# A change to a kernel

A Trainium2 kernel in raw Bass. Each change is traced through the code before it is run; then its result is given, and at the end why.

## The inputs

The reference program's inputs, by name, type and shape:

~~~text
L0_attn_x: float32 [4, 256, 256]
L0_attn_w_qkv: float32 [256, 768]
L0_attn_q_scale: float32 [16]
L0_attn_k_scale: float32 [16]
L0_attn_norm1_w: float32 [256]
L0_attn_norm2_w: float32 [256]
L0_attn_gg_w1: float32 [256, 64]
L0_attn_gg_w2: float32 [64, 1]
L0_attn_w_o: float32 [256, 256]
L0_attn_mem_w1: float32 [256, 1024]
L0_attn_mem_w2: float32 [1024, 256]
L0_attn_ffn_w1: float32 [256, 682]
L0_attn_ffn_w3: float32 [256, 682]
L0_attn_ffn_w2: float32 [682, 256]
L0_ffn_W_up: float32 [256, 256]
L0_ffn_W_down: float32 [256, 256]
L0_ffn_W_gate: float32 [8, 256]
L0_ffn_W_expert: float32 [256, 256]
L1_attn_W_DKV_w: float32 [64, 256]
L1_attn_W_DKV_b: float32 [64]
L1_attn_W_UK_w: float32 [2048, 64]
L1_attn_W_UK_b: float32 [2048]
L1_attn_W_UV_w: float32 [2048, 64]
L1_attn_W_UV_b: float32 [2048]
L1_attn_W_KR_w: float32 [64, 128]
L1_attn_W_KR_b: float32 [64]
L1_attn_W_DQ_w: float32 [192, 256]
L1_attn_W_DQ_b: float32 [192]
L1_attn_W_UQ_w: float32 [2048, 192]
L1_attn_W_UQ_b: float32 [2048]
L1_attn_W_QR_w: float32 [64, 128]
L1_attn_W_QR_b: float32 [64]
L1_attn_W_O_w: float32 [256, 2048]
L1_attn_W_O_b: float32 [256]
L1_ffn_gate_w: float32 [16, 256]
L1_ffn_w1: float32 [16, 352, 256]
L1_ffn_w2: float32 [16, 256, 176]
L1_ffn_shared_w1: float32 [704, 256]
L1_ffn_shared_w2: float32 [256, 352]
~~~

## The kernel

This version passes the check below. Parts that the changes do not touch are left out, as marked.

~~~python
from contextlib import ExitStack
import numpy as np
import concourse.bass as bass
from concourse import mybir
F32 = mybir.dt.float32
R32 = mybir.dt.float32r
BF16 = mybir.dt.bfloat16
I32 = mybir.dt.int32
ALU = mybir.AluOpType
ACT = mybir.ActivationFunctionType
AX_X = mybir.AxisListType.X
T = 1024
NT = T // 128
SLOT = 832
NRAW = 3
NPART = 4
NMORE = 3
LAG = 5
NEG = -1.0e30
SM_OFF = {}
_at = 0
for _name, _n in (("ident", 128), ("cos", 32), ("sin", 32), ("qs", 16), ("ks", 16), ("dk", 2), ("dq", 2),
# ... lines 23 to 25 left out
SM_N = _at
CHUNKS = [("qkv0", 832, True), ("qkv1", 832, True)]
CHUNKS += [(f"fuse{h}", 642, False) for h in range(16)]
CHUNKS += [("wo", 512, True)]
CHUNKS += [(f"mem{j}", 512, True) for j in range(8)]
CHUNKS += [(f"ffn{j}", 768, True) for j in range(6)]
CHUNKS += [("up", 512, True), ("exp", 528, True), ("down", 512, True)]
CHUNKS += [("proj", 768, True)]
CHUNKS += [("gate", 32, True)]
CHUNKS += [(f"moe{j}", 768, True) for j in range(25)]
CH_OFF = {}
_at = 0
for _name, _n, _ in CHUNKS:
    CH_OFF[_name] = _at
    _at += _n
W_N = _at
class Engine:
    def __init__(self, sem):
        self.sem, self.count, self.todo, self.seen = sem, 0, [], {}
    def wait(self, *tokens):
        for sem, value in tokens:
            if self.seen.get(id(sem), 0) < value:
                self.seen[id(sem)] = value
                self.todo.append(lambda e, s=sem, v=value: e.wait_ge(s, v))
    def op(self, f, *tokens, signal=True):
        self.wait(*tokens)
        if signal:
            self.count += 1
            self.todo.append(lambda e: f(e).then_inc(self.sem, 1))
            return (self.sem, self.count)
        self.todo.append(f)
        return None
    def dma(self, out, in_, sem, value, *tokens):
        self.wait(*tokens)
        self.todo.append(lambda e: e.dma_start(out, in_).then_inc(sem, 16))
        return (sem, value)
    def play(self, e):
        for f in self.todo:
            f(e)
class Slot:
    def __init__(self, *parts):
        self.parts, self.free = parts, ()
class Ring:
    def __init__(self, slots):
        self.slots, self.at = slots, 0
    def take(self):
        s = self.slots[self.at % len(self.slots)]
        self.at += 1
        assert s.free is not None
        free, s.free = s.free, None
        return s, free
def build(nc, x, w, sm, sel, out):
    outer = ExitStack()
    with outer:
        def sb(name, shape, dt=F32, ctx=outer):
            return ctx.enter_context(nc.sbuf_tensor(name, shape, dt))
        def semaphore(name):
            return outer.enter_context(nc.semaphore(name))
        banks = [outer.enter_context(nc.psum_tensor(f"ps{i}", [128, 512], F32)) for i in range(8)]
        bank_free = [()] * 8
        def bank_ring(ids):
            r = Ring([Slot(banks[i]) for i in ids])
            for s, i in zip(r.slots, ids):
                s.free = bank_free[i]
            return r
        def ring_done(r, ids):
            for s, i in zip(r.slots, ids):
                bank_free[i] = s.free
        pe = Engine(semaphore("s_pe"))
        dve = Engine(semaphore("s_dve"))
        act = Engine(semaphore("s_act"))
        pool = Engine(semaphore("s_pool"))
        sp = Engine(semaphore("s_sp"))
        XO = sb("XO", [128, NT, 256])
        X1 = sb("X1", [128, NT, 256])
        NB = sb("NB", [128, NT, 256])
        AO = sb("AO", [128, NT, 256])
        AT = (sb("ATh", [128, 2, T], R32), sb("ATl", [128, 2, T], R32))
        BT = (sb("BTh", [128, 2, T], R32), sb("BTl", [128, 2, T], R32))
        SM = sb("SM", [128, SM_OFF["mask0"][0]])
        sm_ = lambda n: SM[:, SM_OFF[n][0]:SM_OFF[n][1]]
        ident = sm_("ident")
        raws = [(sb(f"wr{i}", [128, SLOT]), semaphore(f"s_w{i}")) for i in range(NRAW)]
        parts = [(sb(f"wh{i}", [128, SLOT], R32), sb(f"wl{i}", [128, SLOT], R32)) for i in range(NPART)]
        NTW = (sb("NTh", [128, 8, 256], R32), sb("NTl", [128, 8, 256], R32))
        MTW = (sb("MTh", [128, 2, 1024], R32), sb("MTl", [128, 2, 1024], R32))
        RTW = (sb("RTh", [128, 2, 16], R32), sb("RTl", [128, 2, 16], R32))
        bout = sb("bout", [128, 256])
        negh = sb("negh", [128, 128])
        st = sb("st", [128, NT, 6])
        mv = sb("mv", [128, NT, 2])
        ve = sb("ve", [128, NT])
        rs = sb("rs", [128, NT])
        r2 = sb("r2", [128, NT])
        v2 = sb("v2", [128, NT])
        s_in = semaphore("s_in")
        s_sm = semaphore("s_sm")
        s_out = semaphore("s_out")
        xv = x.rearrange("(t p) d -> p t d", p=128)
        s_x2 = semaphore("s_x2")
        n_early = SM_OFF["mask0"][0]
        t_x = [sp.dma(XO[:, 0:4, :], xv[:, 0:4, :], s_in, 16)]
        t_sm = sp.dma(SM[:, 0:n_early], sm[:, 0:n_early], s_sm, 16)
        index = {n: i for i, (n, _, _) in enumerate(CHUNKS)}
        loaded, raw_read, split_done, slot_of = {}, {}, {}, {}
        slots = [[b, (), len(CHUNKS)] for b in parts]
        def more_slots(bufs, last, token):
            slots.extend([b, token, index[last]] for b in bufs)
            pump()
        nxt = {"load": 0, "split": 0}
        def pump():
            going = True
            while going:
                going = False
                i = nxt["load"]
                if i < len(CHUNKS) and (i < NRAW or i - NRAW in raw_read):
                    name, n, _ = CHUNKS[i]
                    buf, sem = raws[i % NRAW]
                    free = (raw_read[i - NRAW],) if i >= NRAW else ()
                    loaded[i] = sp.dma(buf[:, 0:n], w[:, CH_OFF[name]:CH_OFF[name] + n], sem, 16 * (i // NRAW + 1), *free)
                    nxt["load"] += 1
                    going = True
                i = nxt["split"]
                while i < len(CHUNKS) and not CHUNKS[i][2]:
                    i += 1
                nxt["split"] = i
                if i < len(CHUNKS) and i in loaded:
                    open_ = [q for q in slots if q[1] is not None and i <= q[2]]
                    if open_:
                        slot = min(open_, key=lambda q: (q[2], q[3] if len(q) > 3 else 0))
                        n = CHUNKS[i][1]
                        raw, (hi, lo) = raws[i % NRAW][0], slot[0]
                        free, slot[1] = slot[1], None
                        slot_of[i] = slot
                        t = pool.op(lambda e, raw=raw, hi=hi, n=n: e.tensor_scalar(
                            hi[:, 0:n], raw[:, 0:n], 1.0, 0.0, ALU.mult, ALU.add), loaded[i], *free)
                        t = pool.op(lambda e, raw=raw, hi=hi, lo=lo, n=n: e.tensor_tensor(
                            lo[:, 0:n], raw[:, 0:n], hi[:, 0:n].bitcast(F32), ALU.subtract), t)
                        split_done[i] = raw_read[i] = t
                        nxt["split"] += 1
                        going = True
        def chunk(name):
            i = index[name]
            if CHUNKS[i][2]:
                hi, lo = slot_of[i][0]
                return hi, lo, split_done[i]
            return raws[i % NRAW][0], None, loaded[i]
        def chunk_done(name, token):
            i = index[name]
            if CHUNKS[i][2]:
                slot_of[i][1:] = [(token,), slot_of[i][2], i]
            else:
                raw_read[i] = token
            pump()
        t_negh = pool.op(lambda e: e.memset(negh[:, :], -0.5))
        pump()
        t_x.append(sp.dma(XO[:, 4:8, :], xv[:, 4:8, :], s_x2, 16))
        s_mk = semaphore("s_mk")
        masks = AO[:, :, :].rearrange("p t d -> p (t d)")[:, 0:896]
        t_mk = sp.dma(masks, sm[:, n_early:], s_mk, 16)
        def mm3(o, terms, *tokens, first=True, last=True, skip=False, signal=True):
            n = len(terms)
            pe.wait(*tokens)
            t = None
            for i, ((lh, ll), (rh, rl)) in enumerate(terms):
                for c, (a, b) in enumerate(((lh, rh), (lh, rl), (ll, rh))):
                    fin = i == n - 1 and c == 2
                    t = pe.op(lambda e, a=a, b=b, s=(first and i == 0 and c == 0), p=(last and fin):
                              e.matmul(o, a, b, start=s, stop=p, skip_group_check=skip), signal=fin and signal)
            return t
        def split_from(hi, lo, src, *tokens, scale=None):
            if scale is None:
                a = act.op(lambda e: e.copy(hi, src), *tokens)
                return dve.op(lambda e: e.tensor_tensor(lo, src, hi.bitcast(F32), ALU.subtract), a)
            a = act.op(lambda e: e.activation(hi, src, ACT.Copy, scale=scale), *tokens)
            return dve.op(lambda e: e.scalar_tensor_tensor(out=lo, in0=src, scalar=scale, in1=hi.bitcast(F32),
                                                           op0=ALU.mult, op1=ALU.subtract), a)
        def turn(src, dst, ring, half, ready, free=(), scale=None):
            done = []
            for k in range(2):
                s, fr = ring.take()
                b = s.parts[0]
                for c in range(4):
                    t = pe.op(lambda e, c=c, k=k, b=b: e.transpose(b[:, c * 128:(c + 1) * 128],
                              src[:, half * 4 + c, k * 128:(k + 1) * 128], ident), ready[c], t_sm, *fr,
                              signal=c == 3)
                sl = slice(half * 512, half * 512 + 512)
                t = split_from(dst[0][:, k, sl], dst[1][:, k, sl], b[:, :], t, *free,
                               scale=None if scale is None else scale[:, k:k + 1])
                s.free = (t,)
                done.append(t)
            return done[-1]
        def tilemean(src, half, ready, tiles=(0, 1, 2, 3)):
            for c in tiles:
                t = half * 4 + c
                a = dve.op(lambda e, t=t: e.bn_stats(st[:, t, :], src[:, t, :]), ready[c], signal=True)
                a = dve.op(lambda e, t=t: e.bn_aggr(mv[:, t, :], st[:, t, :]), a)
            return a
        def rsqrt_small(o, i, *tokens):
            n = i.shape[-1]
            return pool.op(lambda e: e.tensor_tensor(o, i, negh[:, 0:n], ALU.pow), t_negh, *tokens)
        def rsqrt_newton(y, v, hx, tmp, *tokens):
            dve.op(lambda e: e.tensor_scalar(hx, v, -0.5, None, ALU.mult), *tokens)
            d = dve.op(lambda e: e.tensor_scalar(y.bitcast(I32), v.bitcast(I32), -0.5, 1597463007.0, ALU.mult, ALU.add))
            for _ in range(3):
                d = dve.op(lambda e: e.tensor_tensor(tmp, y, y, ALU.mult), d)
                d = dve.op(lambda e: e.tensor_tensor(tmp, tmp, hx, ALU.mult), d)
                d = dve.op(lambda e: e.scalar_tensor_tensor(out=y, in0=tmp, scalar=1.5, in1=y, op0=ALU.add,
                                                            op1=ALU.mult), d)
            return d
        def layernorm(src, dst, half, ready, free=(), tiles=(0, 1, 2, 3)):
            return layernorm_apply(src, dst, half, layernorm_rstd(half, tilemean(src, half, ready, tiles)), free)
        def layernorm_rstd(half, a):
            hs = slice(half * 4, half * 4 + 4)
            a = dve.op(lambda e: e.tensor_scalar(ve[:, hs], mv[:, hs, 1], 1e-5, None, ALU.add), a)
            return rsqrt_small(rs[:, hs], ve[:, hs], a)
        def layernorm_apply(src, dst, half, p, free=()):
            out_ = []
            for c in range(4):
                t = half * 4 + c
                out_.append(dve.op(lambda e, t=t: e.tensor_scalar(dst[:, t, :], src[:, t, :], mv[:, t, 0:1],
                                   rs[:, t:t + 1], ALU.subtract, ALU.mult), p, *free))
            return out_
        l0 = ExitStack()
        VK = sb("VK", [128, NT, 16 * 33], ctx=l0)
        QKT = sb("QKT", [128, 4, T], ctx=l0)
        KB = [sb("KB0", [128, 8, 256], ctx=l0)]
        identb = sb("identb", [128, 128], BF16, ctx=l0)
        mb0 = sb("mb0", [128, 512], BF16, ctx=l0)
        mb1 = sb("mb1", [128, 384], BF16, ctx=l0)
        mx = sb("mx", [128, 6, 4], ctx=l0)
        rc = sb("rc", [128, 4, 8], ctx=l0)
        rg = sb("rg", [128, 4, 8], ctx=l0)
        lq = ExitStack()
        QKf = [sb(f"QKf{i}", [128, 512], ctx=lq) for i in range(4)]
        QSf = [sb(f"QSf{i}", [128, 512], ctx=lq) for i in range(4)]
        QRf = [sb(f"QRf{i}", [128, 512], ctx=lq) for i in range(2)]
        sso = sb("sso", [128, NT * 32], ctx=lq)
        rq = sb("rq", [128, NT * 32], ctx=lq)
        hx = sb("hx", [128, 64], ctx=lq)
        ntmp = sb("ntmp", [128, 64], ctx=lq)
        CT = sb("CT", [128, 2, 2, 16], ctx=lq)
        ST = sb("ST", [128, 2, 2, 16], ctx=lq)
        gth = sb("gth", [128, 2, 64], ctx=lq)
        gsl = sb("gsl", [128, 2, 64], ctx=lq)
        gj = sb("gj", [128, 64], ctx=lq)
        gz = sb("gz", [128, NT], ctx=lq)
        gt = sb("gt", [128, NT], ctx=lq)
        gq = sb("gq", [128, NT], ctx=lq)
        cosv = sm_("cos").rearrange("p (t d) -> p t d", t=2)
        sinv = sm_("sin").rearrange("p (t d) -> p t d", t=2)
        for s_, f_, nm in ((0, 0.25, "qs"), (1, 1.0, "ks")):
            sc = sm_(nm)
            full = sc.unsqueeze(1).to_broadcast([128, 2, 16])
            lowb = sc[:, 0:8].unsqueeze(1).to_broadcast([128, 2, 8])
            highb = sc[:, 8:16].unsqueeze(1).to_broadcast([128, 2, 8])
            dve.op(lambda e, s_=s_, f_=f_, full=full: e.scalar_tensor_tensor(
                out=CT[:, :, s_, :], in0=cosv, scalar=f_, in1=full, op0=ALU.mult, op1=ALU.mult), t_sm)
            dve.op(lambda e, s_=s_, f_=f_, highb=highb: e.scalar_tensor_tensor(
                out=ST[:, :, s_, 0:8], in0=sinv[:, :, 0:8], scalar=f_, in1=highb, op0=ALU.mult, op1=ALU.mult))
            t_tab = dve.op(lambda e, s_=s_, f_=f_, lowb=lowb: e.scalar_tensor_tensor(
                out=ST[:, :, s_, 8:16], in0=sinv[:, :, 8:16], scalar=f_, in1=lowb, op0=ALU.mult, op1=ALU.mult))
        vk4 = VK[:, :, :].rearrange("p t (h e) -> p t h e", h=16)
        t_ones = pool.op(lambda e: e.memset(vk4[:, :, :, 32:33], 1.0))
        f_m0, f_m1, f_n, f_b = bank_ring((0,)), bank_ring((1,)), bank_ring((2,)), bank_ring((3,))
        sbias, fb = f_b.take()
        def fuse(h):
            raw, _, tw = chunk(f"fuse{h}")
            uq, uk, uv, wo_ = raw[:, 0:256], raw[:, 256:321], raw[:, 321:385], raw[:, 386:642]
            buv = raw[:, 385:386]
            if h % 4 == 0:
                fuse.m = [f_m0.take(), f_m1.take()]
            if h % 4 == 0:
                fuse.tok = []
            for k in range(2):
                s, fr = fuse.m[k]
                p = pe.op(lambda e, s=s, k=k, h=h: e.matmul(s.parts[0][:, (h % 4) * 65:(h % 4) * 65 + 65],
                          uq[:, k * 128:(k + 1) * 128], uk, start=True, stop=True), tw, *fr)
            if h % 2 == 0:
                fuse.n = f_n.take()
            s, fr = fuse.n
            lo_ = 64 * (h % 2)
            pn = pe.op(lambda e, s=s, lo_=lo_: e.matmul(s.parts[0][lo_:lo_ + 64, 0:256], uv, wo_, start=True, stop=True), *fr)
            pb = pe.op(lambda e, h=h: e.matmul(sbias.parts[0][:, 0:256], buv.to_broadcast([128, 128]), wo_, start=h == 0,
                                               stop=h == 15), *fb)
            chunk_done(f"fuse{h}", pb)
            if h % 2 == 1:
                j = h // 2
                t = split_from(NTW[0][:, j, :], NTW[1][:, j, :], s.parts[0][:, 0:256], pn)
                s.free = (t,)
            if h % 4 == 3:
                j = h // 4
                for k in range(2):
                    s, fr = fuse.m[k]
                    v = s.parts[0][:, 0:260].rearrange("p (h c) -> p h c", c=65)
                    mh_, ml_ = (m[:, k, j * 256:j * 256 + 256].rearrange("p (h c) -> p h c", c=64) for m in MTW)
                    t = split_from(mh_, ml_, v[:, :, 0:64], p)
                    t = split_from(RTW[0][:, k, 4 * j:4 * j + 4], RTW[1][:, k, 4 * j:4 * j + 4], v[:, :, 64], t)
                    s.free = (t,)
                fuse.done = t
            if h == 15:
                fuse.bias = dve.op(lambda e: e.tensor_tensor(bout[:, :], sbias.parts[0][:, 0:256], sm_("bo"), ALU.add), pb)
                sbias.free = (fuse.bias,)
                for r, ids in ((f_m0, (0,)), (f_m1, (1,)), (f_n, (2,)), (f_b, (3,))):
                    ring_done(r, ids)
        ring4 = bank_ring((4, 5, 6, 7))
        t_h = [None, None]
        xn, rd0 = {}, {}
        def first_norm(half):
            hs = slice(half * 4, half * 4 + 4)
            xn[half] = layernorm(XO, X1, half, [t_x[half]] * 4)
            a = dve.op(lambda e, hs=hs: e.tensor_tensor(v2[:, hs], rs[:, hs], rs[:, hs], ALU.mult))
            a = dve.op(lambda e, hs=hs: e.tensor_tensor(v2[:, hs], v2[:, hs], mv[:, hs, 1], ALU.mult), a)
            a = dve.op(lambda e, hs=hs: e.tensor_scalar(v2[:, hs], v2[:, hs], 1e-6, None, ALU.add), a)
            p = rsqrt_small(r2[:, hs], v2[:, hs], a)
            rd0[half] = [dve.op(lambda e, t=t: e.tensor_scalar(NB[:, t, :], X1[:, t, :], r2[:, t:t + 1], None, ALU.mult), p,
                                xn[half][t % 4]) for t in range(half * 4, half * 4 + 4)]
        def first_turn(half):
            t_h[half] = turn(NB, AT, ring4, half, rd0[half], scale=sm_("nw")[:, 0:2])
        qkf = Ring([Slot(b) for b in QKf])
        qsf = Ring([Slot(b) for b in QSf])
        qrf = Ring([Slot(b) for b in QRf])
        w0h, w0l, t_w0 = chunk("qkv0")
        w1h, w1l, t_w1 = chunk("qkv1")
        t_vk, t_qkt, t_rope = [None] * NT, [None] * NT, [None] * NT
        t_gz, t_v, held, t_sq = [None] * NT, [None] * NT, {}, [None] * NT
        def project(t):
            tt = t % 2
            ts_ = slice(t * 128, (t + 1) * 128)
            sa, fa = ring4.take()
            ba = sa.parts[0]
            xs = [(AT[0][:, k, ts_], AT[1][:, k, ts_]) for k in range(2)]
            pa = mm3(ba[:, :], [(xs[0], (w0h[:, 0:512], w0l[:, 0:512])), (xs[1], (w1h[:, 0:512], w1l[:, 0:512]))],
                     t_h[t // 4], t_w0, t_w1, *fa)
            sv, fv = ring4.take()
            bv = sv.parts[0]
            project.last = mm3(bv[:, 0:320], [(xs[0], (w0h[:, 512:832], w0l[:, 512:832])),
                                              (xs[1], (w1h[:, 512:832], w1l[:, 512:832]))], *fv)
            s1, f1 = qkf.take()
            s2, f2 = qsf.take()
            QK, QS = s1.parts[0], s2.parts[0]
            a1 = act.op(lambda e: e.activation(QS[:, :], ba[:, :], ACT.Square), pa, *f2)
            a2 = act.op(lambda e: e.copy(QK[:, :], ba[:, :]), *f1)
            sa.free = (a2,)
            t_v[t] = act.op(lambda e: e.copy(vk4[:, t, :, 0:16], bv[:, 0:256].rearrange("p (h d) -> p h d", h=16)),
                            project.last)
            a4 = act.op(lambda e: e.activation(gth[:, tt, :], bv[:, 256:320], ACT.Tanh, scale=0.5),
                        *([t_gz[t - 2]] if t >= 2 else []))
            t_sq[t] = dve.op(lambda e: e.tensor_reduce(sso[:, t * 32:t * 32 + 32], QS[:, :].rearrange("p (h d) -> p h d", d=16),
                                                       AX_X, ALU.add), a1)
            d = dve.op(lambda e: e.scalar_tensor_tensor(out=gsl[:, tt, :], in0=gth[:, tt, :], scalar=1.0,
                       in1=bv[:, 256:320], op0=ALU.add, op1=ALU.mult), a4)
            sv.free = (d,)
            t_gz[t] = dve.op(lambda e: e.tensor_tensor_reduce(gj[:, :], gsl[:, tt, :], sm_("ggw2"), 0.5, 0.0,
                             ALU.mult, ALU.add, gz[:, t:t + 1]), d, *([t_gz[t - 1]] if t else []))
            held[t] = (s1, s2, a2)
        def head_norms(b):
            cs = slice(b * 64, b * 64 + 64)
            d = dve.op(lambda e: e.tensor_scalar(sso[:, cs], sso[:, cs], 1.0 / 16, 1e-6, ALU.mult, ALU.add), t_sq[2 * b + 1])
            t_rope[2 * b] = t_rope[2 * b + 1] = rsqrt_newton(rq[:, cs], sso[:, cs], hx[:, :], ntmp[:, :], d)
            ag = act.op(lambda e: e.activation(gt[:, 2 * b:2 * b + 2], gz[:, 2 * b:2 * b + 2], ACT.Tanh, scale=0.5),
                        t_gz[2 * b + 1])
            held[("g", b)] = dve.op(lambda e: e.scalar_tensor_tensor(out=gq[:, 2 * b:2 * b + 2], in0=gt[:, 2 * b:2 * b + 2],
                                    scalar=1.0, in1=sm_("dk"), op0=ALU.add, op1=ALU.mult), ag)
        def rotate(t):
            tt = t % 2
            s1, s2, a2 = held[t]
            s3, f3 = qrf.take()
            QK, QS, QR = s1.parts[0], s2.parts[0], s3.parts[0]
            d = dve.op(lambda e: e.tensor_tensor(
                QK[:, :].rearrange("p (h d) -> p h d", d=16), QK[:, :].rearrange("p (h d) -> p h d", d=16),
                rq[:, t * 32:t * 32 + 32].unsqueeze(2).to_broadcast([128, 32, 16]), ALU.mult), a2, t_rope[t])
            q4 = QK[:, :].rearrange("p (s h d) -> p s h d", s=2, d=16)
            o4 = QS[:, :].rearrange("p (s h d) -> p s h d", s=2, d=16)
            r4 = QR[:, :].rearrange("p (s h d) -> p s h d", s=2, d=16)
            for lo_ in (0, 8):
                for s_ in range(2):
                    pq = pool.op(lambda e, lo_=lo_, s_=s_: e.tensor_tensor(
                        o4[:, s_, :, lo_:lo_ + 8], q4[:, s_, :, 8 - lo_:16 - lo_],
                        ST[:, tt, s_, lo_:lo_ + 8].unsqueeze(1).to_broadcast([128, 16, 8]), ALU.mult), d, t_tab)
            for s_ in range(2):
                dc = dve.op(lambda e, s_=s_: e.tensor_tensor(
                    r4[:, s_], q4[:, s_], CT[:, tt, s_, :].unsqueeze(1).to_broadcast([128, 16, 16]), ALU.mult), d, *f3)
            held[t] = (s1, s2, s3, dc, pq)
        def rotated(t):
            tt = t % 2
            s1, s2, s3, dc, pq = held[t]
            QS, QR = s2.parts[0], s3.parts[0]
            dr = dve.op(lambda e: e.tensor_tensor(QR[:, :], QR[:, :], QS[:, :], ALU.add), dc, pq)
            s1.free = (dc, pq)
            s2.free = (dr,)
            t_vk[t] = dve.op(lambda e: e.tensor_scalar(
                vk4[:, t, :, 16:32], QR[:, 256:512].rearrange("p (h d) -> p h d", d=16),
                gq[:, t:t + 1], None, ALU.mult), dr, held[("g", t // 2)])
            held[t] = (s3, dr)
        def turned_qk(t):
            s3, dr = held[t]
            QR = s3.parts[0]
            bs, fr = ring4.take()
            b = bs.parts[0]
            for c in range(4):
                p = pe.op(lambda e, c=c: e.transpose(b[:, c * 128:(c + 1) * 128], QR[:, c * 128:(c + 1) * 128], ident),
                          dr, *fr, signal=c == 3)
            t_qkt[t] = act.op(lambda e: e.copy(QKT[:, :, t * 128:(t + 1) * 128],
                                               b[:, :].rearrange("p (c n) -> p c n", c=4)), p)
            bs.free = (t_qkt[t],)
            s3.free = (p, t_vk[t])
        first_norm(0)
        fuse(0)
        fuse(1)
        first_turn(0)
        first_norm(1)
        nf = 2
        kbr = Ring([Slot(KB[0])])
        kb_now = {}
        def make_kb(b, g):
            s, fr = kbr.take()
            for h in range(8):
                eng = dve if h % 2 else pool
                tk = eng.op(lambda e, h=h, s=s: e.tensor_scalar(
                    s.parts[0][:, h, :], QKT[:, 2 + g, b * 256:(b + 1) * 256], sm_("mh")[:, h:h + 1], 0.0,
                    ALU.mult, ALU.add), t_qkt[2 * b], t_qkt[2 * b + 1], *fr)
                if h == 6:
                    tp = tk
            kb_now[(b, g)] = (s, (tp, tk))
        for b in range(5):
            for t in (2 * b, 2 * b + 1):
                if b < 4:
                    project(t)
                    for _ in range(2):
                        if nf < 16:
                            fuse(nf)
                            nf += 1
# ... lines 459 to 465 left out
            if b == 3:
                chunk_done("qkv0", project.last)
                chunk_done("qkv1", project.last)
            if b < 4:
                head_norms(b)
                rotate(2 * b)
                rotate(2 * b + 1)
            if b == 3:
                make_kb(0, 0)
                t_cb = act.op(lambda e: e.copy(identb[:, :], ident), t_sm)
                t_cb = act.op(lambda e: e.copy(mb0[:, :], masks[:, 0:512]), t_mk)
                t_cb = act.op(lambda e: e.copy(mb1[:, :], masks[:, 512:896]))
        ring_done(ring4, (4, 5, 6, 7))
        lq_end = (last_of(pe), last_of(act), last_of(dve), last_of(pool))
        lq.close()
        KB.append(sb("KB1", [128, 8, 256], ctx=l0))
        P0 = [sb(f"P0{i}", [128, 4, 128], ctx=l0) for i in range(2)]
        P1 = [sb(f"P1{i}", [128, 2, 256], ctx=l0) for i in range(3)]
        SS = [sb(f"SS{i}", [128, 512], ctx=l0) for i in range(2)]
        PT = [sb(f"PT{i}", [128, 512], ctx=l0) for i in range(3)]
        for b in P1:
            t_p1z = pool.op(lambda e, b=b: e.memset(b[:, :, 0:64], 0.0), *lq_end)
        rS, rT, rO, rM = bank_ring((0, 1, 2)), bank_ring((3, 4)), bank_ring((5, 6)), bank_ring((7,))
        pr0 = Ring([Slot(b) for b in P0])
# ... lines 490 to 506 left out
        def scores(u):
# ... lines 508 to 510 left out
            bk = s.parts[0]
            n = 512 if qt == 0 else 384
            cols = slice(0, 128) if qt == 0 else slice(64, 256)
            pe.op(lambda e: e.matmul(bk[:, 0:n], QKT[:, g, b * 256 + qt * 128:b * 256 + qt * 128 + 128],
                                     kb.parts[0][:, h0:h0 + nh, cols], start=True, stop=False), *tk, *fr, signal=False)
            p = pe.op(lambda e: e.matmul(bk[:, 0:n], identb[:, :], (mb0 if qt == 0 else mb1)[:, :], start=False,
                                         stop=True), t_cb)
            if h0 + nh == 8 and qt == 1:
                kb.free = (p,)
            sm1, fm = mxr.take()
# ... lines 521 to 524 left out
            d2 = dve.op(lambda e: e.tensor_tensor(s2.parts[0][:, 0:n].rearrange("p (h k) -> p h k", h=nh), v,
                                                  m[:, 0:nh].unsqueeze(2).to_broadcast([128, nh, n // nh]),
                                                  ALU.subtract), d1, *f2)
            s.free = (d2,)
            sm1.free = (d2,)
            s3, f3 = (pr0 if qt == 0 else pr1).take()
            dst = s3.parts[0][:, :, :] if qt == 0 else s3.parts[0][:, :, 64:256]
            a = act.op(lambda e: e.activation(dst, s2.parts[0][:, 0:n].rearrange("p (h k) -> p h k", h=nh), ACT.Exp),
                       d2, *f3)
            s2.free = (a,)
            return s3, a
        def turns(u, s3, a):
# ... lines 537 to 544 left out
            s4, f4 = ptr.take()
            a = act.op(lambda e: e.copy(s4.parts[0][:, :], bk[:, :]), p, *f4)
            s.free = (a,)
            return s4, a
        obank = {}
        def weigh(u, s4, a):
# ... lines 551 to 556 left out
            for i in range(nh):
                h = h0 + i
                o = bk[:, h * 33:(h + 1) * 33]
                H = 8 * g + h
                if qt == 0:
                    p = pe.op(lambda e, o=o, i=i, H=H: e.matmul(o, s4.parts[0][:, i * 128:(i + 1) * 128], vk4[:, t, H, :],
                              start=True, stop=True), a, t_v[t], t_ones, t_vk[t], *fo, signal=i == nh - 1)
                else:
                    for k in range(2):
                        p = pe.op(lambda e, o=o, i=i, k=k, H=H: e.matmul(
                            o, s4.parts[0][:, (2 * i + k) * 128:(2 * i + k + 1) * 128], vk4[:, t - 1 + k, H, :],
                            start=k == 0, stop=k == 1), a, t_v[t], t_ones, t_vk[t], *fo,
                            signal=i == nh - 1 and k == 1)
            s4.free = (p,)
            if h0 + nh < 8:
# ... lines 572 to 574 left out
            c1, c2 = sr.parts
            d = dve.op(lambda e: e.reciprocal(c1, o3[:, :, 32]), p, *fr)
            d1 = dve.op(lambda e: e.tensor_scalar(c2, c1, sm_("dq")[:, qt:qt + 1], None, ALU.mult), d)
            hd = slice(g * 128, g * 128 + 128)
            d2 = dve.op(lambda e: e.tensor_tensor(AO[:, t, hd].rearrange("p (h d) -> p h d", d=16), o3[:, :, 0:16],
                                                  c1.unsqueeze(2).to_broadcast([128, 8, 16]), ALU.mult))
            d3 = dve.op(lambda e: e.tensor_tensor(NB[:, t, hd].rearrange("p (h d) -> p h d", d=16), o3[:, :, 16:32],
                                                  c2.unsqueeze(2).to_broadcast([128, 8, 16]), ALU.mult), d1, t_h[1])
            so.free = (d3,)
            sr.free = (d3,)
# ... lines 585 to 587 left out
        def o_project(t, ring):
            hi, lo, tw = chunk("wo")
            s, fr = ring.take()
            b = s.parts[0]
            ts_ = slice(t * 128, (t + 1) * 128)
            p = mm3(b[:, 0:256], [((BT[0][:, k, ts_], BT[1][:, k, ts_]), (hi[:, k * 256:k * 256 + 256], lo[:, k * 256:k * 256 + 256]))
                                  for k in range(2)], tw, t_at[t // 4], *fr)
            t_ow[t] = act.op(lambda e: e.copy(AO[:, t, :], b[:, 0:256]), p)
            s.free = (t_ow[t],)
            if t == NT - 1:
                chunk_done("wo", p)
        def turn_qm(half, ring):
            t_qm[half] = turn(NB, AT, ring, half, t_ao[half * 4:half * 4 + 4])
        def turn_at(half, ring):
            t_at[half] = turn(AO, BT, ring, half, t_ao[half * 4:half * 4 + 4])
# ... lines 603 to 605 left out
        s_out_, t_out_ = {}, {}
        n = len(units)
        for i in range(n + 3):
            if 0 <= i - 2 < n:
                t_out_[i - 2] = turns(units[i - 2], *s_out_[i - 2])
            if i < n:
                if i % 6 == 3 and i // 6 + 1 < 8:
                    j = i // 6 + 1
                    make_kb(j // 2, j % 2)
# ... lines 615 to 622 left out
        ring_done(rM, (7,))
        l0_end = (last_of(pe), last_of(act), last_of(dve), last_of(pool))
        l0.close()
        top = sb("top", [128, NT, 8])
# ... lines 627 to 629 left out
        tp8 = sb("tp8", [128, NT, 8])
        nm = sb("nm", [128, 4, NT])
        chr_ = sb("chr", [128, NT, 16], R32)
        cl = sb("cl", [128, NT, 32])
# ... lines 634 to 636 left out
        HH = [(sb(f"HHh{i}", [128, 512], R32, ctx=mlp), sb(f"HHl{i}", [128, 512], R32, ctx=mlp)) for i in range(3)]
# ... lines 638 to 645 left out
        def run_mlp(names, gated, ring, xin, ready, before=(), after=lambda half: (), combine=None, lag=LAG, wait_for=1, at={}):
            n = len(names)
            yfree = [bank_free[i] for i in range(4)]
            pend, pieces, tail = [], list(before), {}
            ytok = [None] * NT
            def down(j, half, hslot, th):
                hi, lo, _ = chunk(names[j])
                o = 512 if gated else 256
                for c in range(4):
                    t = half * 4 + c
                    tk = mm3(ybank(t), [((hslot.parts[0][:, c * 128:(c + 1) * 128], hslot.parts[1][:, c * 128:(c + 1) * 128]),
                                         (hi[:, o:o + 256], lo[:, o:o + 256]))], th, *(yfree[t // 2] if j == 0 else ()),
                             first=(j == 0 and t % 2 == 0), last=j == n - 1, skip=True, signal=c == 3 or j == n - 1)
                    ytok[t] = tk
                hslot.free = (tk,)
# ... lines 661 to 666 left out
            def step(j, half):
                hi, lo, tw = chunk(names[j])
                sl = slice(half * 512, half * 512 + 512)
                xs = [(xin[0][:, k, sl], xin[1][:, k, sl]) for k in range(2)]
                got = []
                cc = combine is not None and j >= 3
                for part in range(2 if gated else 1):
                    sg, fg = ring.take()
                    o = part * 256
                    pg = mm3(sg.parts[0][:, :], [((hi[:, o + k * 128:o + k * 128 + 128], lo[:, o + k * 128:o + k * 128 + 128]),
                                                  xs[k]) for k in range(2)], tw, ready[half], *fg)
                    got.append((sg, pg))
                if cc:
                    sc, fc = ring.take()
                    pc = combine(sc.parts[0], j - 3, sl, *fc)
                s1, f1 = t1r.take()
                s2, f2 = t2r.take()
                A, B = s1.parts[0], s2.parts[0]
# ... lines 685 to 688 left out
                if gated:
# ... lines 690 to 694 left out
                    if cc:
                        d = dve.op(lambda e, c=sc.parts[0]: e.tensor_tensor(B[:, :], B[:, :], c[:, :], ALU.mult), d, pc)
                        sc.free = (d,)
                else:
                    d = dve.op(lambda e: e.scalar_tensor_tensor(out=B[:, :], in0=A[:, :], scalar=1.0, in1=A[:, :],
                                                                op0=ALU.add, op1=ALU.mult), a, *f2)
# ... lines 701 to 711 left out
            for i, (j, half) in enumerate(order):
# ... lines 713 to 715 left out
                step(j, half)
                if len(pend) > wait_for:
                    down(*pend.pop(0))
                if (j, half) in at:
# ... lines 720 to 727 left out
        def ybank(t):
            return banks[t // 2][:, (t % 2) * 256:(t % 2) * 256 + 256]
        ring4 = bank_ring((4, 5, 6, 7))
        turn_qm(1, ring4)
        def second_half():
            turn_at(1, ring4)
            for t in range(4, 8):
                o_project(t, ring4)
        t_x1, t_xo, t_x, t_x2 = [None] * NT, [None] * NT, [None] * NT, [None] * NT
        t_hf, t_hm = [None, None], [None, None]
        def after_mem(half, y):
            def one(t):
                s1, f1 = t1r.take()
                A = s1.parts[0]
                a = act.op(lambda e: e.activation(A[:, 0:256], ybank(t), ACT.Tanh, scale=0.5), y[t | 1], *f1)
                bank_free[t // 2] = (a,)
                d = dve.op(lambda e: e.scalar_tensor_tensor(out=A[:, 0:256], in0=A[:, 0:256], scalar=1.0,
                           in1=AO[:, t, :], op0=ALU.add, op1=ALU.mult), a, t_ow[t])
                d = dve.op(lambda e: e.scalar_tensor_tensor(out=X1[:, t, :], in0=A[:, 0:256], scalar=0.5,
                           in1=X1[:, t, :], op0=ALU.mult, op1=ALU.add), d)
                s1.free = (d,)
                t_x1[t] = d
            def pair(c):
                one(half * 4 + c)
                one(half * 4 + c + 1)
            def norm():
                hs = slice(half * 4, half * 4 + 4)
                a = tilemean(X1, half, t_x1[half * 4:half * 4 + 4])
                a = dve.op(lambda e: e.tensor_tensor(v2[:, hs], mv[:, hs, 0], mv[:, hs, 0], ALU.mult), a)
                a = dve.op(lambda e: e.scalar_tensor_tensor(out=v2[:, hs], in0=v2[:, hs], scalar=1e-6,
                           in1=mv[:, hs, 1], op0=ALU.add, op1=ALU.add), a)
                p = rsqrt_small(r2[:, hs], v2[:, hs], a)
                norm.rd = [dve.op(lambda e, t=t: e.tensor_scalar(NB[:, t, :], X1[:, t, :], r2[:, t:t + 1], None, ALU.mult),
                                  p, t_qm[1]) for t in range(half * 4, half * 4 + 4)]
            def turned():
                for t in range(half * 4, half * 4 + 4):
                    t_xo[t] = pool.op(lambda e, t=t: e.tensor_tensor(XO[:, t, :], XO[:, t, :], X1[:, t, :], ALU.add),
                                      t_x1[t])
                t_hf[half] = turn(NB, BT, ring4, half, norm.rd, scale=sm_("nw")[:, 2:4])
            return [lambda: pair(0), lambda: pair(2), norm] + [lambda: None] * (1 - half) + [turned]
        rest = run_mlp([f"mem{j}" for j in range(8)], False, ring4, AT, t_qm, before=[second_half], after=after_mem,
                       wait_for=2)
        t_hn = [None, None]
        def after_ffn(half, y):
            def add():
                for t in range(half * 4, half * 4 + 4):
                    t_x[t] = dve.op(lambda e, t=t: e.tensor_tensor(XO[:, t, :], XO[:, t, :], ybank(t), ALU.add),
                                    y[t | 1], t_xo[t])
                    bank_free[t // 2] = (t_x[t],)
            def mean():
                mean.a = tilemean(XO, half, t_x[half * 4:half * 4 + 4])
            def norm():
                norm.rd = layernorm_apply(XO, NB, half, layernorm_rstd(half, mean.a), free=(t_hf[half],))
            def turned():
                t_hn[half] = turn(NB, AT, ring4, half, norm.rd)
# ... lines 783 to 852 left out
        QH = [(sb(f"QHh{i}", [128, 8, 256], R32, ctx=l1), sb(f"QHl{i}", [128, 8, 256], R32, ctx=l1)) for i in range(2)]
        UT = (sb("UTh", [128, 4, 256], R32, ctx=l1), sb("UTl", [128, 4, 256], R32, ctx=l1))
        CD = (sb("CDh", [128, T], R32, ctx=l1), sb("CDl", [128, T], R32, ctx=l1))
        x1f = X1[:, :, :].rearrange("p t d -> p (t d)")
        aof = AO[:, :, :].rearrange("p t d -> p (t d)")
        CF = x1f[:, 0:1024]
        CN = x1f[:, 1024:1536].rearrange("p (t c) -> p t c", t=NT)
        rr = sb("rr", [128, NT, 16], ctx=l1)
        rrs = sb("rrs", [128, NT, 16], ctx=l1)
        PB = [sb(f"PB{i}", [128, 4, 256], ctx=l1) for i in range(3)]
        PN = [aof[:, i * 512:i * 512 + 512] for i in range(4)]
# ... lines 864 to 866 left out
        SC = float(1.0 / np.sqrt(128.0))
# ... lines 868 to 941 left out
        def l1_exp(b, j, got):
# ... lines 943 to 953 left out
            P = sp_.parts[0]
# ... lines 955 to 961 left out
        def l1_norm(ss, sp_, a):
            m, P = ss.parts[0], sp_.parts[0]
            d = dve.op(lambda e: e.reciprocal(m[:, 16:20], m[:, 12:16]), a)
            ready = []
            for c in range(4):
                t = pool.op(lambda e, c=c: e.tensor_scalar(P[:, c, :], P[:, c, :], m[:, 16 + c:17 + c], 1.0, ALU.mult,
                                                           ALU.mult), d)
                if c % 2:
                    ready.append(t)
            ss.free = (t,)
            return sp_, ready
        def l1_turns(b, j, sp_, ready):
            P = sp_.parts[0]
# ... lines 975 to 989 left out
        def l1_weigh(b, j, got):
            s, fr = rU.take()
            bk = s.parts[0]
            for i, (s4, a) in enumerate(got):
                o = 64 * i
                for kc in range(2):
                    p = pe.op(lambda e, kc=kc, o=o, s4=s4: e.matmul(bk[o:o + 64, :], CN[:, 2 * b + kc, :],
                              s4.parts[0][:, kc * 256:kc * 256 + 256], start=kc == 0, stop=kc == 1),
                              a, t_cn[b // 2], *fr, signal=kc == 1)
                s4.free = (p,)
            return s, p
        def l1_keep_hi(s, p):
            su, fr = utr.take()
            return s, su, act.op(lambda e: e.copy(su.parts[0], s.parts[0]), p, *fr)
        def l1_keep_lo(s, su, a):
            s.free = (dve.op(lambda e: e.tensor_tensor(su.parts[1], s.parts[0], su.parts[0].bitcast(F32), ALU.subtract), a),)
            return su, s.free[0]
        t_x3 = [None] * NT
        def l1_out(b, j, su, ready):
            for qt in range(2):
                qs_ = slice(qt * 128, qt * 128 + 128)
                p = mm3(banks[7][:, qt * 256:qt * 256 + 256], [((su.parts[0][:, qs_], su.parts[1][:, qs_]),
                        (NTW[0][:, j, :], NTW[1][:, j, :]))], ready, *(bank_free[7] if j == 0 else ()),
                        first=j == 0 and qt == 0, last=j == 7, skip=True)
            su.free = (p,)
            return p
        def l1_add(b, p):
            v = XO[:, 2 * b:2 * b + 2, :]
            d = dve.op(lambda e: e.tensor_tensor(v, v, banks[7][:, :].rearrange("p (t n) -> p t n", t=2), ALU.add), p)
            bank_free[7] = (d,)
            t_x3[2 * b] = t_x3[2 * b + 1] = dve.op(lambda e: e.tensor_tensor(
                v, v, bout[:, :].unsqueeze(1).to_broadcast([128, 2, 256]), ALU.add), d, fuse.bias)
        t_h4 = [None, None]
        rd4 = [None, None]
        def last_norm(half):
            rd4[half] = layernorm(XO, NB, half, t_x3[half * 4:half * 4 + 4], free=(t_hl[half],),
                                  tiles=(2, 3) if half else (0, 1, 2, 3))
        def last_turn(half, ring):
            t_h4[half] = turn(NB, AT, ring, half, rd4[half], free=(t_cq[1],))
# ... lines 1029 to 1070 left out
        def half1_norm():
            rd_l[1] = layernorm_apply(XO, NB, 1, layernorm_rstd(1, ffn_down.mean), free=(t_hn[1],))
        def turn1(k):
            s, fr = rM.take()
            bk = s.parts[0]
            for c in range(4):
                t = pe.op(lambda e, c=c: e.transpose(bk[:, c * 128:(c + 1) * 128], NB[:, 4 + c, k * 128:(k + 1) * 128],
                                                     ident), rd_l[1][c], *fr, signal=c == 3)
            t_hl[1] = split_from(AT[0][:, k, 512:1024], AT[1][:, k, 512:1024], bk[:, :], t)
            s.free = (t_hl[1],)
# ... lines 1081 to 1134 left out
        HH = [(sb(f"VVh{i}", [128, 512], R32, ctx=m1), sb(f"VVl{i}", [128, 512], R32, ctx=m1)) for i in range(3)]
# ... lines 1136 to 1145 left out
        s_sel = semaphore("s_sel")
# ... lines 1147 to 1149 left out
        def spread(half):
            s, fr = ring4.take()
            for c in range(4):
                p = pe.op(lambda e, c=c: e.transpose(s.parts[0][0:32, c * 128:(c + 1) * 128],
                          cl[:, half * 4 + c, :], ident), gates[half], *fr)
            t_ct[half] = act.op(lambda e: e.copy(CTr[:, half * 512:half * 512 + 512], s.parts[0][0:32, :]), p)
            s.free = (t_ct[half],)
        def combine(b, j, sl, *fr):
            return pe.op(lambda e: e.matmul(b[:, :], SELr[:, j * 128:(j + 1) * 128], CTr[:, sl], start=True, stop=True),
                         t_sel, t_ct[sl.start // 512], *fr)
        ov = out.rearrange("(t p) d -> p t d", p=128)
        sent = []
        def after_moe(half, y):
            def one(c):
                t = half * 4 + c
                d = dve.op(lambda e: e.tensor_tensor(XO[:, t, :], XO[:, t, :], ybank(t), ALU.add), y[t | 1])
                sent.append(sp.dma(ov[:, t, :], XO[:, t, :], s_out, 16 * len(sent) + 16, d))
            return [lambda c=c: one(c) for c in range(4)]
# ... lines 1168 to 1179 left out
            def _(e):
                sp.play(e)
            @block.tensor
            def _(e):
                pe.play(e)
            @block.vector
            def _(e):
                dve.play(e)
            @block.scalar
            def _(e):
                act.play(e)
            @block.gpsimd
            def _(e):
                pool.play(e)
def last_of(engine):
    return (engine.sem, engine.count)
def _layout(i):
    f = np.float32
    a = {k: np.asarray(v) for k, v in i.items()}
    def kmajor(m):
        return m.reshape(-1, 128, m.shape[-1]).transpose(1, 0, 2).reshape(128, -1)
    def pad(m, n, axis):
        w = [(0, 0)] * m.ndim
        w[axis] = (0, n - m.shape[axis])
        return np.pad(m, w)
# ... lines 1205 to 1240 left out
    def put(name, v):
        sm[:, SM_OFF[name][0]:SM_OFF[name][1]] = v
# ... lines 1243 to 1247 left out
    cos, sin = np.cos(fr).astype(f), np.sin(fr).astype(f)
# ... lines 1249 to 1270 left out
    put("mask0", np.tile(m0, (1, 4)))
    put("mask1", np.tile(m1, (1, 2)))
# ... lines 1273 to 1277 left out
def kernel(**inputs):
    import concourse.bacc as _bacc
    from concourse import mybir as _mybir
    from concourse.bass_utils import run_bass_kernel_spmd as _run
    nc = _bacc.Bacc("TRN2", target_bir_lowering=False, num_devices=1)
    arrays = {f"in_{k}": np.ascontiguousarray(v) for k, v in _layout(inputs).items()}
    args = [nc.dram_tensor(k, v.shape, _mybir.dt.from_np(v.dtype), kind="ExternalInput").ap() for k, v in arrays.items()]
    o = nc.dram_tensor("out_dram", (T, 256), F32, kind="ExternalOutput").ap()
    build(nc, *args, o)
    r = _run(nc, [arrays], core_ids=[0])
    return r.results[0]["out_dram"].reshape(4, 256, 256)
~~~

## The check

Each version is built for the chip and then run in the instruction-level simulator with its race detector on. The run must end, and the outputs must be finite and agree with the reference within bounds. A version can fail by a data race, a semaphore race, a deadlock, NaN or inf, wrong values, a read of memory that it has not written, or a refusal by the build. The simulator fills memory that was never written with NaN and refuses most reads of bytes that still belong to an earlier tile.

## Change 1, to the kernel above

~~~diff
--- before.py
+++ after.py
@@ -133,7 +133,7 @@
             slots.extend([b, token, index[last]] for b in bufs)
             pump()
         nxt = {"load": 0, "split": 0}
-        def pump():
+        def pump(until=len(CHUNKS)):
             going = True
             while going:
                 going = False
@@ -149,7 +149,7 @@
                 while i < len(CHUNKS) and not CHUNKS[i][2]:
                     i += 1
                 nxt["split"] = i
-                if i < len(CHUNKS) and i in loaded:
+                if i < until and i in loaded:
                     open_ = [q for q in slots if q[1] is not None and i <= q[2]]
                     if open_:
                         slot = min(open_, key=lambda q: (q[2], q[3] if len(q) > 3 else 0))
@@ -157,10 +157,15 @@
                         raw, (hi, lo) = raws[i % NRAW][0], slot[0]
                         free, slot[1] = slot[1], None
                         slot_of[i] = slot
-                        t = pool.op(lambda e, raw=raw, hi=hi, n=n: e.tensor_scalar(
-                            hi[:, 0:n], raw[:, 0:n], 1.0, 0.0, ALU.mult, ALU.add), loaded[i], *free)
-                        t = pool.op(lambda e, raw=raw, hi=hi, lo=lo, n=n: e.tensor_tensor(
-                            lo[:, 0:n], raw[:, 0:n], hi[:, 0:n].bitcast(F32), ALU.subtract), t)
+                        if i < 2:
+                            t = act.op(lambda e, raw=raw, hi=hi, n=n: e.copy(hi[:, 0:n], raw[:, 0:n]), loaded[i])
+                            t = dve.op(lambda e, raw=raw, hi=hi, lo=lo, n=n: e.tensor_tensor(
+                                lo[:, 0:n], raw[:, 0:n], hi[:, 0:n].bitcast(F32), ALU.subtract), t)
+                        else:
+                            t = pool.op(lambda e, raw=raw, hi=hi, n=n: e.tensor_scalar(
+                                hi[:, 0:n], raw[:, 0:n], 1.0, 0.0, ALU.mult, ALU.add), loaded[i], *free)
+                            t = pool.op(lambda e, raw=raw, hi=hi, lo=lo, n=n: e.tensor_tensor(
+                                lo[:, 0:n], raw[:, 0:n], hi[:, 0:n].bitcast(F32), ALU.subtract), t)
                         split_done[i] = raw_read[i] = t
                         nxt["split"] += 1
                         going = True
@@ -178,8 +183,8 @@
                 raw_read[i] = token
             pump()
         t_negh = pool.op(lambda e: e.memset(negh[:, :], -0.5))
-        pump()
         t_x.append(sp.dma(XO[:, 4:8, :], xv[:, 4:8, :], s_x2, 16))
+        pump(0)
         s_mk = semaphore("s_mk")
         masks = AO[:, :, :].rearrange("p t d -> p (t d)")[:, 0:896]
         t_mk = sp.dma(masks, sm[:, n_early:], s_mk, 16)
@@ -272,19 +277,6 @@
         gz = sb("gz", [128, NT], ctx=lq)
         gt = sb("gt", [128, NT], ctx=lq)
         gq = sb("gq", [128, NT], ctx=lq)
-        cosv = sm_("cos").rearrange("p (t d) -> p t d", t=2)
-        sinv = sm_("sin").rearrange("p (t d) -> p t d", t=2)
-        for s_, f_, nm in ((0, 0.25, "qs"), (1, 1.0, "ks")):
-            sc = sm_(nm)
-            full = sc.unsqueeze(1).to_broadcast([128, 2, 16])
-            lowb = sc[:, 0:8].unsqueeze(1).to_broadcast([128, 2, 8])
-            highb = sc[:, 8:16].unsqueeze(1).to_broadcast([128, 2, 8])
-            dve.op(lambda e, s_=s_, f_=f_, full=full: e.scalar_tensor_tensor(
-                out=CT[:, :, s_, :], in0=cosv, scalar=f_, in1=full, op0=ALU.mult, op1=ALU.mult), t_sm)
-            dve.op(lambda e, s_=s_, f_=f_, highb=highb: e.scalar_tensor_tensor(
-                out=ST[:, :, s_, 0:8], in0=sinv[:, :, 0:8], scalar=f_, in1=highb, op0=ALU.mult, op1=ALU.mult))
-            t_tab = dve.op(lambda e, s_=s_, f_=f_, lowb=lowb: e.scalar_tensor_tensor(
-                out=ST[:, :, s_, 8:16], in0=sinv[:, :, 8:16], scalar=f_, in1=lowb, op0=ALU.mult, op1=ALU.mult))
         vk4 = VK[:, :, :].rearrange("p t (h e) -> p t h e", h=16)
         t_ones = pool.op(lambda e: e.memset(vk4[:, :, :, 32:33], 1.0))
         f_m0, f_m1, f_n, f_b = bank_ring((0,)), bank_ring((1,)), bank_ring((2,)), bank_ring((3,))
@@ -333,20 +325,25 @@
         xn, rd0 = {}, {}
         def first_norm(half):
             hs = slice(half * 4, half * 4 + 4)
-            xn[half] = layernorm(XO, X1, half, [t_x[half]] * 4)
-            a = dve.op(lambda e, hs=hs: e.tensor_tensor(v2[:, hs], rs[:, hs], rs[:, hs], ALU.mult))
-            a = dve.op(lambda e, hs=hs: e.tensor_tensor(v2[:, hs], v2[:, hs], mv[:, hs, 1], ALU.mult), a)
-            a = dve.op(lambda e, hs=hs: e.tensor_scalar(v2[:, hs], v2[:, hs], 1e-6, None, ALU.add), a)
-            p = rsqrt_small(r2[:, hs], v2[:, hs], a)
-            rd0[half] = [dve.op(lambda e, t=t: e.tensor_scalar(NB[:, t, :], X1[:, t, :], r2[:, t:t + 1], None, ALU.mult), p,
+            a = tilemean(XO, half, [t_x[half]] * 4)
+            a = dve.op(lambda e: e.tensor_scalar(ve[:, hs], mv[:, hs, 1], 1e-5, None, ALU.add), a)
+            p = rsqrt_small(rs[:, hs], ve[:, hs], a)
+            a = dve.op(lambda e: e.reciprocal(v2[:, hs], ve[:, hs]))
+            a = dve.op(lambda e: e.tensor_tensor(v2[:, hs], v2[:, hs], mv[:, hs, 1], ALU.mult), a)
+            a = dve.op(lambda e: e.tensor_scalar(v2[:, hs], v2[:, hs], 1e-6, None, ALU.add), a)
+            p2 = rsqrt_small(r2[:, hs], v2[:, hs], a)
+            if half == 0:
+                pump(1)
+            xn[half] = layernorm_apply(XO, X1, half, p)
+            rd0[half] = [dve.op(lambda e, t=t: e.tensor_scalar(NB[:, t, :], X1[:, t, :], r2[:, t:t + 1], None, ALU.mult), p2,
                                 xn[half][t % 4]) for t in range(half * 4, half * 4 + 4)]
+            if half == 0:
+                pump(2)
         def first_turn(half):
             t_h[half] = turn(NB, AT, ring4, half, rd0[half], scale=sm_("nw")[:, 0:2])
         qkf = Ring([Slot(b) for b in QKf])
         qsf = Ring([Slot(b) for b in QSf])
         qrf = Ring([Slot(b) for b in QRf])
-        w0h, w0l, t_w0 = chunk("qkv0")
-        w1h, w1l, t_w1 = chunk("qkv1")
         t_vk, t_qkt, t_rope = [None] * NT, [None] * NT, [None] * NT
         t_gz, t_v, held, t_sq = [None] * NT, [None] * NT, {}, [None] * NT
         def project(t):
@@ -431,6 +428,21 @@
             bs.free = (t_qkt[t],)
             s3.free = (p, t_vk[t])
         first_norm(0)
+        w0h, w0l, t_w0 = chunk("qkv0")
+        w1h, w1l, t_w1 = chunk("qkv1")
+        cosv = sm_("cos").rearrange("p (t d) -> p t d", t=2)
+        sinv = sm_("sin").rearrange("p (t d) -> p t d", t=2)
+        for s_, f_, nm in ((0, 0.25, "qs"), (1, 1.0, "ks")):
+            sc = sm_(nm)
+            full = sc.unsqueeze(1).to_broadcast([128, 2, 16])
+            lowb = sc[:, 0:8].unsqueeze(1).to_broadcast([128, 2, 8])
+            highb = sc[:, 8:16].unsqueeze(1).to_broadcast([128, 2, 8])
+            dve.op(lambda e, s_=s_, f_=f_, full=full: e.scalar_tensor_tensor(
+                out=CT[:, :, s_, :], in0=cosv, scalar=f_, in1=full, op0=ALU.mult, op1=ALU.mult), t_sm)
+            dve.op(lambda e, s_=s_, f_=f_, highb=highb: e.scalar_tensor_tensor(
+                out=ST[:, :, s_, 0:8], in0=sinv[:, :, 0:8], scalar=f_, in1=highb, op0=ALU.mult, op1=ALU.mult))
+            t_tab = dve.op(lambda e, s_=s_, f_=f_, lowb=lowb: e.scalar_tensor_tensor(
+                out=ST[:, :, s_, 8:16], in0=sinv[:, :, 8:16], scalar=f_, in1=lowb, op0=ALU.mult, op1=ALU.mult))
         fuse(0)
         fuse(1)
         first_turn(0)
~~~

### Trace

1. Hunks in order.
 a. `pump(until=len(CHUNKS))`: a new bound on splits; loads keep their own bound.
 b. The split test becomes `i < until and i in loaded`.
 c. For `i < 2` (qkv0, qkv1) the split moves from pool to an `act` copy into `hi` plus a `dve` subtract into `lo`, without `*free`; other chunks stay on pool.
 d. `pump()` becomes `pump(0)`, after the second XO load; semaphores s_x2, s_w0 to s_w2.
 e. The CT/ST table block is removed from its early place.
 f. `first_norm` is rewritten: it touches ve, rs, v2, r2, X1, NB, and calls `pump(1)` and `pump(2)` for half 0.
 g. The `chunk("qkv0")` and `chunk("qkv1")` lookups leave their place before `project`.
 h. The lookups and the tables come back after `first_norm(0)`.

2. Hunks a, b, d: does the pump still load what is used? `pump(0)`: load index 0, 1, 2 satisfies `i < NRAW`, so three DMAs are queued with values 16, 16, 16 on three semaphores. Index 3 needs `0 in raw_read`, false. Split index 0 fails `0 < 0`. `pump(1)`: chunk 0 splits into slots[0], raw_read[0] is set, and load 3 (fuse1) goes to raws[0] with value 32 after that token. Load 4 needs raw_read[1]; it stops. `pump(2)`: chunk 1 splits into slots[1], load 4 (fuse2) goes to raws[1], load 5 needs raw_read[2], absent. The split index skips to 18 (`wo`) and fails `18 < 2`. `fuse(0)` uses loaded[2], `fuse(1)` loaded[3]; both exist. Its `chunk_done` then calls `pump()` with the full bound. No lookup misses its key.

3. Hunk c: is raws[0] reused too early by load 3? SP waits on the `dve` token of the subtract. That subtract waited on the `act` token, and the copy waited on `loaded[0]`. Both readers are therefore finished, and the semaphore's first value, 16, has been consumed before its second increment can be issued. Dropping `*free` matters only if it is nonempty: slots start as `[b, (), len(CHUNKS)]`, and chunks 0 and 1 take the first two, untouched. It is empty.

4. Are the operands of the new split legal? ScalarE reads and writes SBUF, and a plain copy is one of its operations; the fp32r output is the form `split_from` already asks of it. The subtract has raw and hi, both starting at partition 0, so the Trainium skill's warning on VectorE inputs in different quadrants does not apply. PE later waits on t_w0 and t_w1, now `dve` tokens, in `project`.

5. Can the queues lock? SP's list begins XO half, SM, XO half, loads 0 to 2, masks, load 3. Nothing before load 3 waits on an engine. Load 3 waits on DVE, which waits on ACT, which waits on load 0, already issued. No cycle appears. DVE meets the two subtracts inside `first_norm(0)`, after work that needs only XO and pool's small powers.

6. Hunks e, g, h: are the tables written before use? CT and ST are written by DVE after `first_norm(0)`; the first readers are in `rotate`, after `project` and `head_norms`. Pool waits `t_tab`. DVE's CT read carries `d`, a later DVE count, so it lies behind the table writes. `t_sm` remains on the first table op of each trip. w0h and w1h are bound before the first `project` call. This place holds.

7. Hunk f, run for half 0, with DVE counts. `tilemean` issues four pairs of bn_stats and bn_aggr: counts 1 to 8. Then `a = dve.op(lambda e: e.tensor_scalar(ve[:, hs], mv[:, hs, 1], 1e-5, ...), a)` waits for s_dve >= 8 and becomes count 9, writing ve[:, 0:4]. `rsqrt_small(rs, ve, a)` makes pool wait for 9. Then comes `a = dve.op(lambda e: e.reciprocal(v2[:, hs], ve[:, hs]))`, count 10, with no token at all.

8. Question: is there anything on DVE between count 9 and count 10 that waits for 9? `op` calls `self.wait(*tokens)` with an empty tuple, so no wait is put in `todo`. The rsqrt goes to pool's list, not DVE's; pool's wait for 9 orders pool only. The largest s_dve value DVE has waited for is 8. So the two are adjacent: the tensor_scalar writes ve[:, 0:4] and the reciprocal reads those 16 bytes per partition.

9. Does the same queue close it? The Trainium skill, on VectorE, states that the drain between ops is not a data-visibility fence and that a same-engine read after write without a semaphore was measured stale; one intervening DVE op would remove it, but none stands here. The operand is 4 columns wide, all within the tail that can be stale. The queue therefore does not close it.

10. Was the tokenless op covered in the old form? The old first v2 op read rs, written by pool; `layernorm_apply` had just made DVE wait on pool's `p` for that value. The new op reads a fresh DVE product instead, and `layernorm_apply` now comes after it. The cover went with the move.

11. How does the rest of the code treat the case? The `tensor_tensor` after the reciprocal carries `a` (10), and the one after that 11. In `project`, even rewriting the scratch gj waits for `t_gz[t - 1]`, also a DVE op. In `weigh`, the op reading c1 without a token follows one that waited `d`. In the printed lines the unguarded ve read is singular.

12. Half 1 repeats it on ve[:, 4:8]: the same tokenless reciprocal right after its ve write, with waits reaching only its bn_aggr count. The algebra is sound: rs squared equals 1/ve, so a completed ve would give the right v2. `layernorm_apply` waits p, and rd0 waits p2 and xn. No other gap shows in this function.

13. Weighing: loads, slot reuse, tables and queue order close. The unordered write and read of ve between adjacent DVE instructions exists on every schedule and is met early, in `first_norm(0)`. A stale or unwritten ve could also yield NaN, but a detector of unordered accesses should name the pair first. The forecast is a data race on ve.

Verdict before the run: it fails with a data race (chance of passing: 10 in 100).

### Result

The version failed with a data race.

~~~text
RaceCondition: Single-core race (core 0)
READ(ve) without proper synchronization with prior op WRITE(ve) which is DVE instruction #9, but this READ is only synchronized with DVE instructions through #8.
Prior Instruction I-5006 : DVE TensorScalarPtr wait:S[s_dve]>=8 out=[dt.float32@ve_set:[[8, 128], [1, 4]]] in=[dt.float32@mv_set+1:[[16, 128], [2, 4]], 0.00001] op0=AluOpType.add reverse0=False op1=AluOpType.bypass reverse1=False apply_transpose=False is_tensor_scalar_addr=False is_scalar_tensor_tensor=False is_tensor_tensor_scan=False negate_second_output=False  update:S[s_dve]++1
Current Instruction I-5007 : DVE Reciprocal out=[dt.float32@v2_set:[[8, 128], [1, 4]]] in=[dt.float32@ve_set:[[8, 128], [1, 4]]]  update:S[s_dve]++1
~~~

## Trying a fix

Steps 7 to 9 found this fault: the message's write is DVE instruction #9, the `tensor_scalar` into `ve`, and its read is the `Reciprocal`, which is synchronized only through #8. The repair can give the reciprocal token 9, already held in `a`; one line serves both halves.

~~~diff
--- before.py
+++ after.py
@@ -329,5 +329,5 @@
             a = dve.op(lambda e: e.tensor_scalar(ve[:, hs], mv[:, hs, 1], 1e-5, None, ALU.add), a)
             p = rsqrt_small(rs[:, hs], ve[:, hs], a)
-            a = dve.op(lambda e: e.reciprocal(v2[:, hs], ve[:, hs]))
+            a = dve.op(lambda e: e.reciprocal(v2[:, hs], ve[:, hs]), a)
             a = dve.op(lambda e: e.tensor_tensor(v2[:, hs], v2[:, hs], mv[:, hs, 1], ALU.mult), a)
             a = dve.op(lambda e: e.tensor_scalar(v2[:, hs], v2[:, hs], 1e-6, None, ALU.add), a)
~~~

`a` still holds the count of the `ve` write when the reciprocal is recorded, because `rsqrt_small` binds nothing to it. DVE then waits for 9, and for the matching count in half 1. The wait adds no count and no cycle, since it names an earlier DVE op. The remaining risk is a second fault hidden behind the first, in the moved splits or in left-out lines; the traced orderings of loads, tables and slots make that unlikely. Chance of passing: 88 in 100.

The patched version passed the check.

The pass confirms that the missing token was the fault the check met; the patched version was not run on a chip. The patch cures it and orders nothing beyond the read of `ve` after its write, in both halves. It keeps every part of the change and gives up only the overlap of the reciprocal with that write. No run tested the other hunks, such as the ACT and DVE splits or the moved tables, alone.

## Why change 1 failed

The rule that decides the case is that a same-engine read after a write needs an explicit drain between them, or a wait, on the reader or on an earlier op of that engine, for the writer's semaphore count or for a token ordered after it. The race detector demands it, and the Trainium skill's page on VectorE measured such a read stale at the writer's tail. On a chip. The read follows directly and covers the whole short output, so that page exposes it too; this kernel was not run there. Before the change, only Pool read `ve` in the printed lines, under token `a`.

The trace in hindsight. Steps 7 to 9 decided it, and the run bears out their counts and their finding that the same queue gives no cover.

Steps 10 and 11 hold: the old tokenless v2 op was covered by the wait in `layernorm_apply`, and the unguarded `ve` read is singular in the printed lines.

The patched version's pass settles the moved tables, the early ACT and DVE splits and the dropped `*free` for the simulator, together and not one by one. The half 1 repeat in step 12 is not named by the message, but the same patched line serves it.

To carry over. When a rewrite makes a DVE op read what the DVE op just before it wrote, check that DVE has an explicit drain between them or waits, at the reader, for the writer's count or for a token ordered after it, such as that of a Pool op that waited for the writer; a token given to another engine's op orders nothing on DVE unless DVE waits for that op or for one ordered after it.
